# Swin transformer block: layer norms, windowed attention and an MLP

A Trainium2 kernel in raw Bass, and a series of changes to it. Each change is traced through the code, then its result is given.

The kernel processes four images of 32 channels as 128 partitions, in eight strips of eight image rows (512 columns each). For each strip the tensor engine centers x, forms variances, q, k and v, scores the eight windows, transposes the shifted scores, attends and projects. The scalar engine does the squares, `Ln`/`Exp` pairs, PSUM copies and `Gelu`, the vector engine adds the bias, finds maxima, divides and adds residuals, and GpSimd subtracts maxima, masks keys and scales the second norm. The engines run as separate queues that work on neighbouring strips at once. The eight PSUM banks (`S_PS` 0 to 3, `T_PS` 4 and 5, `X_PS` 6, `Y_PS` 7) are reused many times, and counting semaphores alone order the engines.

## The inputs

The reference program's inputs, by name, type and shape:

~~~text
x: float32 [4, 32, 64, 64]
L0_conv_ln1_g: float32 [32]
L0_conv_ln1_b: float32 [32]
L0_conv_qkv_w: float32 [96, 32]
L0_conv_qkv_b: float32 [96]
L0_conv_rpb: float32 [225, 4]
L0_conv_proj_w: float32 [32, 32]
L0_conv_proj_b: float32 [32]
L0_conv_ln2_g: float32 [32]
L0_conv_ln2_b: float32 [32]
L0_conv_fc1_w: float32 [128, 32]
L0_conv_fc1_b: float32 [128]
L0_conv_fc2_w: float32 [32, 128]
L0_conv_fc2_b: float32 [32]
~~~

## The kernel

This version passes the check below.

~~~python
from contextlib import ExitStack
import concourse.bass as bass
from concourse import mybir
def swin_block_kernel(nc, x, ln1_g, ln1_b, qkv_w, qkv_b, rpb, proj_w, proj_b,
                      ln2_g, ln2_b, fc1_w, fc1_b, fc2_w, fc2_b, out):
    fp32 = mybir.dt.float32
    ALU, ACT, AX = mybir.AluOpType, mybir.ActivationFunctionType, mybir.AxisListType
    B, C, H, W = x.shape
    WS = 8
    NT = WS * WS
    NH = rpb.shape[1]
    HD = C // NH
    G = B
    NW = W // WS
    TC = WS * W
    NCH = H // WS
    HID = fc1_w.shape[0]
    SIDE = 2 * WS - 1
    NU = 8 * NCH
    NSB = 6
    x_v = x.rearrange("b c h w -> (b c) (h w)")
    out_v = out.rearrange("b c h w -> (b c) (h w)")
    ctx = ExitStack()
    with ctx:
        def sb(name, shape, dt=fp32):
            return ctx.enter_context(nc.sbuf_tensor(name, shape, dt))
        def sem(name):
            return ctx.enter_context(nc.semaphore(name))
        x_sb = sb("x_sb", [128, NCH, TC])
        x1_sb = sb("x1_sb", [128, NCH, TC])
        h2_sb = sb("h2_sb", [128, NCH, TC])
        y_sb = sb("y_sb", [128, NCH, TC])
        hid = sb("hid", [128, 2, G, TC])
        sq1 = sb("sq1", [128, TC])
        rstd1 = sb("rstd1", [128, TC])
        sq2 = sb("sq2", [128, TC])
        rstd2 = sb("rstd2", [128, TC])
        h1 = sb("h1", [128, 2, NW, NT])
        q_sb = sb("q_sb", [128, 2, TC])
        k_sb = sb("k_sb", [128, TC])
        k_m = sb("k_m", [128, 2, NH, TC])
        v_blk = sb("v_blk", [128, 2, NW * G, 64])
        s_sb = sb("s_sb", [128, NSB, 2, NH, NT])
        mx = sb("mx", [128, 4, 2 * NH])
        pt = sb("pt", [128, 8, 2, 2, 128])
        den = sb("den", [128, 2, 256])
        att = sb("att", [128, TC])
        blank = sb("blank", [128, 128])
        ident = sb("ident", [128, 128])
        bmask = sb("bmask", [128, G, C])
        mean_m = sb("mean_m", [128, 128])
        cent_m = sb("cent_m", [128, 128])
        ones_h = sb("ones_h", [128, 2, 32])
        eps = sb("eps", [128, 1])
        sel = sb("sel", [128, G, NH])
        hmask = sb("hmask", [128, NH])
        raw_b = sb("raw_b", [NT, WS, WS * NH])
        bias_t = sb("bias_t", [128, NH, NT])
        vec_r = sb("vec_r", [9, C])
        vec_x = sb("vec_x", [9, G, C])
        vec = sb("vec", [128, 9])
        fc1_bc = sb("fc1_bc", [HID, 1])
        w_nat = sb("w_nat", [3 * C, C])
        w_rep = sb("w_rep", [3 * C, G, C])
        p_nat = sb("p_nat", [C, C])
        p_rep = sb("p_rep", [C, G, C])
        f1_nat = sb("f1_nat", [HID, C])
        f1_rep = sb("f1_rep", [HID, G, C])
        f2_nat = sb("f2_nat", [C, HID])
        raw_w = sb("raw_w", [128, 3, G, C])
        wqk = sb("wqk", [128, 2, 128])
        wv = sb("wv", [128, 2, G * 2, HD])
        wp = sb("wp", [128, G, C])
        f1_t = sb("f1_t", [128, HID])
        f1_s = sb("f1_s", [128, HID])
        f2_st = sb("f2_st", [HID, C])
        bq = sb("bq", [128, 4])
        bkm = sb("bkm", [128, NH])
        fb1 = sb("fb1", [HID, 1])
        ps = ctx.enter_context(nc.psum_tensor("ps", [128, 8, TC], fp32))
        S_PS = [ps[:, g, :] for g in range(G)]
        T_PS = [ps[:, 4, :], ps[:, 5, :]]
        X_PS, Y_PS = ps[:, 6, :], ps[:, 7, :]
        OD_PS = [S_PS[1], Y_PS]
        x_in = [sem(f"x_in{c}") for c in range(NCH)]
        w_in, late_in, bias_in = sem("w_in"), sem("late_in"), sem("bias_in")
        ident_ready, sel_ready, hmask_ready = sem("ident_ready"), sem("sel_ready"), sem("hmask_ready")
        const_ready, blank_v, blank_ready = sem("const_ready"), sem("blank_v"), sem("blank_ready")
        rep_ready, late_rep_ready = sem("rep_ready"), sem("late_rep_ready")
        setup_t, setup_v, setup_b = sem("setup_t"), sem("setup_v"), sem("setup_b")
        weights_ready, late_ready = sem("weights_ready"), sem("late_ready")
        centered1, squared1, var1_ready = sem("centered1"), sem("squared1"), sem("var1_ready")
        log1, rstd1_ready, h1_ready = sem("log1"), sem("rstd1_ready"), sem("h1_ready")
        q_ready, k_ready, q_copied, k_copied = sem("q_ready"), sem("k_ready"), sem("q_copied"), sem("k_copied")
        k_masked, v_ready, v_copied = sem("k_masked"), sem("v_ready"), sem("v_copied")
        scored, biased, maxed, shifted = sem("scored"), sem("biased"), sem("maxed"), sem("shifted")
        turned, expd = sem("turned"), sem("expd")
        attended, summed = sem("attended"), sem("summed")
        den_log, den_ready, divided = sem("den_log"), sem("den_ready"), sem("divided")
        projected, x1_ready = sem("projected"), sem("x1_ready")
        centered2, squared2, var2_ready = sem("centered2"), sem("squared2"), sem("var2_ready")
        log2, rstd2_ready, h2_ready = sem("log2"), sem("rstd2_ready"), sem("h2_ready")
        kept2, k_scaled = sem("kept2"), sem("k_scaled")
        hidden_ready, gelu_ready, down_ready, y_ready = sem("hidden_ready"), sem("gelu_ready"), sem("down_ready"), sem("y_ready")
        stored = sem("stored")
        block = ctx.enter_context(nc.Block())
        def there(c):
            return 0 <= c < NCH
        def unit(c, r, u):
            return 8 * c + 2 * r + u
        def unit_of(c, t, g):
            return 8 * c + 4 * t + g
        def low(c):
            return c == 0 or c % 2 == 1
        def first_bank(c):
            return 0 if low(c) else 3
        @block.sync
        def _(sp):
            def load_x(c):
                sp.dma_start(x_sb[:, c, :], x_v[:, TC * c:TC * (c + 1)]).then_inc(x_in[c], 16)
            def load_vector(row, vector, landed):
                n = vector.shape[0] // C
                sp.dma_start(vec_r[row:row + n, :], vector.rearrange("(n c) -> n c", c=C)).then_inc(landed, 16)
            load_x(0)
            sp.dma_start(p_nat[:, :], proj_w).then_inc(late_in, 16)
            sp.dma_start(f1_nat[:, :], fc1_w).then_inc(late_in, 16)
            sp.dma_start(f2_nat[:, :], fc2_w).then_inc(late_in, 16)
            for row, vector in ((5, proj_b), (6, ln2_g), (7, ln2_b), (8, fc2_b)):
                load_vector(row, vector, late_in)
            sp.dma_start(fc1_bc[:, :], fc1_b.rearrange("(p o) -> p o", o=1)).then_inc(late_in, 16)
            for c in range(1, NCH):
                load_x(c)
            for c in range(NCH - 1):
                sp.wait_ge(y_ready, c + 1)
                sp.dma_start(out_v[:, TC * c:TC * (c + 1)], y_sb[:, c, :]).then_inc(stored, 16)
            for half in range(2):
                cols = slice(TC * half // 2, TC * (half + 1) // 2)
                sp.wait_ge(y_ready, NCH + half)
                sp.dma_start(out_v[:, TC * (NCH - 1):][:, cols], y_sb[:, NCH - 1, cols]).then_inc(stored, 16)
            sp.wait_ge(stored, 16 * (NCH + 1))
        @block.gpsimd
        def _(pool):
            pool.memset(ident[:, :], 0.0).then_inc(ident_ready, 1)
            pool.wait_ge(ident_ready, 1)
            pool.affine_select(out=ident[:, :], in_=ident[:, :], compare_op=ALU.not_equal, fill=1.0,
                               base=0, pattern=[[-1, 128]], channel_multiplier=1).then_inc(ident_ready, 1)
            pool.memset(sel[:, :, :], 1.0).then_inc(sel_ready, 1)
            pool.wait_ge(sel_ready, 1)
            pool.affine_select(out=sel[:, :, :], in_=sel[:, :, :], compare_op=ALU.is_ge, fill=0.0,
                               base=0, pattern=[[-C, G], [-HD, NH]], channel_multiplier=1).then_inc(sel_ready, 1)
            pool.wait_ge(sel_ready, 2)
            pool.affine_select(out=sel[:, :, :], in_=sel[:, :, :], compare_op=ALU.is_ge, fill=0.0,
                               base=HD - 1, pattern=[[C, G], [HD, NH]], channel_multiplier=-1).then_inc(sel_ready, 1)
            for ny in range(WS):
                pool.dma_start(raw_b[WS * ny:WS * (ny + 1), :, :],
                               bass.AP(rpb.tensor, rpb.offset + ny * SIDE * NH,
                                       [[NH, WS], [SIDE * NH, WS], [1, WS * NH]])).then_inc(bias_in, 16)
            pool.wait_ge(hmask_ready, 1)
            def mask_keys(f):
                pool.wait_ge(k_copied, f + 1)
                if f >= 2:
                    pool.wait_ge(scored, 8 * (f - 1))
                for h in range(2, NH):
                    ins = pool.tensor_scalar(k_m[:, f % 2, h, :], k_sb[:, :], hmask[:, h:h + 1], 1.0,
                                             ALU.mult, ALU.mult)
                ins.then_inc(k_masked, 1)
            def subtract_max(c, t, g):
                n = unit_of(c, t, g)
                pool.wait_ge(maxed, n + 1)
                tile = s_sb[:, n % NSB, :, :, :].rearrange("p a h m -> p (a h) m")
                pool.tensor_tensor(tile, tile, mx[:, n % 4, :].unsqueeze(2).to_broadcast([128, 2 * NH, NT]),
                                   ALU.subtract).then_inc(shifted, 1)
            def norm2(p):
                pool.wait_ge(kept2, p + 1)
                pool.wait_ge(rstd2_ready, p + 1)
                pool.tensor_tensor(h2_sb[:, p, :], h2_sb[:, p, :], rstd2[:, :], ALU.mult).then_inc(h2_ready, 1)
            for c in range(-1, NCH + 2):
                f = c + 1
                if there(c):
                    for g in range(G):
                        subtract_max(c, 0, g)
                if there(c - 2):
                    norm2(c - 2)
                if there(c):
                    subtract_max(c, 1, 0)
                if f >= 1 and there(f):
                    mask_keys(f)
                if there(c):
                    for g in range(1, G):
                        subtract_max(c, 1, g)
        @block.scalar
        def _(act):
            act.dma_start(w_nat[:, :], qkv_w).then_inc(w_in, 16)
            act.dma_start(vec_r[0:1, :], ln1_g.rearrange("(n c) -> n c", c=C)).then_inc(w_in, 16)
            act.dma_start(vec_r[1:2, :], ln1_b.rearrange("(n c) -> n c", c=C)).then_inc(w_in, 16)
            act.dma_start(vec_r[2:5, :], qkv_b.rearrange("(n c) -> n c", c=C)).then_inc(w_in, 16)
            act.preload_act_table_set("natural_log_exp_and_others")
            def blank_values(b):
                act.wait_ge(blank_ready, 1)
                act.activation(v_blk[:, b, :, :].rearrange("p n k -> p (n k)"),
                               blank[:, :].unsqueeze(1).to_broadcast([128, NW * G // 2, 128]), ACT.Copy)\
                   .then_inc(blank_v, 1)
            blank_values(0)
            act.wait_ge(const_ready, 1)
            def exp_round(c, r):
                n = unit(c, r, 0)
                act.wait_ge(turned, n + 2)
                if n >= 8:
                    act.wait_ge(summed, n // 4 - 1)
                act.activation(pt[:, n % 8:n % 8 + 2, :, :, :].rearrange("p u a k n -> p (u a k n)"),
                               ps[:, 4:6, :].rearrange("p u n -> p (u n)"), ACT.Exp).then_inc(expd, 2)
            def square1(f):
                act.wait_ge(centered1, f + 1)
                if f >= 1:
                    act.wait_ge(var1_ready, f)
                act.activation(sq1[:, :], X_PS, ACT.Square).then_inc(squared1, 1)
            def inv_std1(f):
                act.wait_ge(var1_ready, f + 1)
                if f >= 1:
                    act.wait_ge(h1_ready, f)
                act.activation(rstd1[:, :], S_PS[0], ACT.Ln, bias=eps[:, :]).then_inc(log1, 1)
                act.wait_ge(log1, f + 1)
                act.activation(rstd1[:, :], rstd1[:, :], ACT.Exp, scale=-0.5).then_inc(rstd1_ready, 1)
            def copy_k(f):
                if f == 0:
                    act.wait_ge(weights_ready, 1)
                if f == 1:
                    act.wait_ge(late_ready, 1)
                act.wait_ge(k_ready, f + 1)
                if f >= 1:
                    act.wait_ge(k_masked, f)
                act.activation(k_sb[:, :], X_PS, ACT.Identity, bias=bq[:, 1:2]).then_inc(k_copied, 1)
                if f >= 2:
                    act.wait_ge(scored, 8 * (f - 1))
                if f >= 1:
                    for h in range(2):
                        ins = act.activation(k_m[:, f % 2, h, :], X_PS, ACT.Identity, bias=bkm[:, h:h + 1],
                                             scale=hmask[:, h:h + 1])
                    ins.then_inc(k_scaled, 1)
            def copy_q(f):
                act.wait_ge(q_ready, f + 1)
                if f >= 2:
                    act.wait_ge(scored, 8 * (f - 1))
                act.activation(q_sb[:, f % 2, :], S_PS[0 if f else 1], ACT.Identity, bias=bq[:, 0:1], scale=HD ** -0.5)\
                   .then_inc(q_copied, 1)
            def copy_v(f):
                act.wait_ge(v_ready, f + 1)
                if f < 2:
                    act.wait_ge(blank_v, f + 1)
                if f >= 2:
                    act.wait_ge(attended, 2 * (f - 1))
                for hh in range(2):
                    r = slice(NT * hh, NT * (hh + 1))
                    dst = v_blk[r, f % 2, :, 16:48].rearrange("p w (k e) -> p w k e", e=16)
                    dst = dst[:, :, ::-1, HD * hh:HD * (hh + 1)]
                    src = (S_PS[1] if f else T_PS[0])[r].rearrange("p (w k d) -> p w k d", k=2, d=HD)
                    ins = act.activation(dst, src, ACT.Copy)
                ins.then_inc(v_copied, 1)
            def inv_den(c, t):
                n = 2 * c + t
                act.wait_ge(summed, n + 1)
                if n >= 2:
                    act.wait_ge(divided, n - 1)
                act.activation(den[:, t, :], OD_PS[t][:, 256:512], ACT.Ln).then_inc(den_log, 1)
                act.wait_ge(den_log, n + 1)
                act.activation(den[:, t, :], den[:, t, :], ACT.Exp, scale=-1.0).then_inc(den_ready, 1)
            def square2(p):
                act.wait_ge(kept2, p + 1)
                if p >= 1:
                    act.wait_ge(var2_ready, p)
                act.activation(sq2[:, :], h2_sb[:, p, :], ACT.Square).then_inc(squared2, 1)
            def log_var2(p):
                act.wait_ge(var2_ready, p + 1)
                if p >= 1:
                    act.wait_ge(h2_ready, p)
                act.activation(rstd2[:, :], Y_PS, ACT.Ln, bias=eps[:, :]).then_inc(log2, 1)
            def inv_std2(p):
                act.wait_ge(log2, p + 1)
                act.activation(rstd2[:, :], rstd2[:, :], ACT.Exp, scale=-0.5).then_inc(rstd2_ready, 1)
            def gelu(c):
                if c == 0:
                    act.wait_ge(late_ready, 1)
                act.wait_ge(hidden_ready, c + 1)
                if c >= 2:
                    act.wait_ge(down_ready, c - 1)
                shared = 3 - first_bank(c)
                for images in (slice(shared, shared + 1), slice(0, 3) if low(c) else slice(1, 4)):
                    banks = slice(first_bank(c) + images.start, first_bank(c) + images.stop)
                    act.activation(hid[:, c % 2, images, :].rearrange("p g n -> p (g n)"),
                                   ps[:, banks, :].rearrange("p g n -> p (g n)"),
                                   ACT.Gelu, bias=fb1[:, :]).then_inc(gelu_ready, 1)
            for c in range(-1, NCH + 2):
                f, p = c + 1, c - 1
                if there(f):
                    square1(f)
                if c == 0:
                    blank_values(1)
                if there(p - 1):
                    log_var2(p - 1)
                if there(p):
                    exp_round(p, 3)
                if there(f):
                    inv_std1(f)
                if c >= 1 and there(c):
                    copy_v(c)
                if there(p - 1):
                    inv_std2(p - 1)
                if there(p):
                    inv_den(p, 1)
                if p == NCH - 1:
                    act.preload_act_table_set("gelu_and_others")
                    gelu(0)
                    act.preload_act_table_set("natural_log_exp_and_others")
                if there(c):
                    exp_round(c, 0)
                    exp_round(c, 1)
                if there(f):
                    copy_k(f)
                    if f == 0:
                        copy_q(f)
                        copy_v(f)
                if there(c):
                    inv_den(c, 0)
                if f >= 1 and there(f):
                    copy_q(f)
                if there(p):
                    square2(p)
                if there(c):
                    exp_round(c, 2)
            act.preload_act_table_set("gelu_and_others")
            for c in range(1, NCH):
                gelu(c)
        @block.vector
        def _(dve):
            dve.memset(blank[:, :], 0.0).then_inc(blank_ready, 1)
            dve.memset(eps[:, :], 1e-5)
            dve.memset(ones_h[:, :, :], 0.0)
            dve.memset(bmask[:, :, :], 0.0).then_inc(setup_v, 1)
            dve.wait_ge(setup_v, 1)
            for g in range(G):
                dve.memset(bmask[C * g:C * (g + 1), g, :], 1.0)
            for hh in range(2):
                for hp in range(2):
                    h = 2 * hp + hh
                    ins = dve.memset(ones_h[NT * hh:NT * (hh + 1), hp, HD * h:HD * (h + 1)], 1.0)
            ins.then_inc(setup_v, 1)
            dve.wait_ge(setup_v, 2)
            bm = bmask[:, :, :].rearrange("p g c -> p (g c)")
            dve.tensor_scalar(mean_m[:, :], bm, 1.0 / C, None, ALU.mult).then_inc(setup_v, 1)
            dve.wait_ge(setup_v, 3)
            dve.wait_ge(ident_ready, 2)
            dve.tensor_tensor(cent_m[:, :], ident[:, :], mean_m[:, :], ALU.subtract).then_inc(const_ready, 1)
            dve.wait_ge(sel_ready, 3)
            dve.reduce_sum(hmask[:, :], sel[:, :, :].rearrange("p g h -> p h g"), AX.X).then_inc(hmask_ready, 1)
            def bcast(ap, n):
                return ap.unsqueeze(1).to_broadcast([n, G, C])
            dve.wait_ge(w_in, 16 * 4)
            dve.tensor_copy(w_rep[:, :, :], bcast(w_nat[:, :], 3 * C))
            dve.tensor_copy(vec_x[0:5, :, :], bcast(vec_r[0:5, :], 5)).then_inc(rep_ready, 1)
            def set_up_weights():
                dve.wait_ge(setup_t, 1)
                dve.tensor_copy(vec[:, 0:5], T_PS[0][:, 0:5])
                for s in range(3):
                    ins = dve.tensor_tensor(raw_w[:, s, :, :], bcast(T_PS[0][:, 128 + C * s:128 + C * (s + 1)], 128),
                                            bmask[:, :, :], ALU.mult)
                ins.then_inc(setup_b, 1)
                dve.wait_ge(setup_b, 1)
                raw = raw_w[:, :, :, :].rearrange("p s g c -> p s (g c)")
                dve.tensor_scalar(wqk[:, :, :], raw[:, 0:2, :], vec[:, 0:1], None, ALU.mult)
                dve.tensor_scalar(wv[:, :, :, :].rearrange("p v k d -> p k v d"),
                                  raw[:, 2, :].rearrange("p (k v d) -> p k v d", v=2, d=HD), vec[:, 0:1], None,
                                  ALU.mult).then_inc(setup_b, 1)
                dve.wait_ge(setup_t, 2)
                dve.tensor_scalar(bq[:, 0:1], T_PS[1][:, 0:1], vec[:, 2:3], HD ** -0.5, ALU.add, ALU.mult)
                dve.tensor_scalar(bq[:, 1:2], T_PS[1][:, 1:2], vec[:, 3:4], None, ALU.add)
                dve.tensor_scalar(bq[:, 2:3], T_PS[1][:, 2:3], vec[:, 4:5], None, ALU.add).then_inc(weights_ready, 1)
            def spread_late():
                dve.wait_ge(late_in, 16 * 8)
                dve.tensor_copy(p_rep[:, :, :], bcast(p_nat[:, :], C))
                dve.tensor_copy(f1_rep[:, :, :], bcast(f1_nat[:, :], HID))
                dve.tensor_copy(vec_x[:, :, :], bcast(vec_r[:, :], 9)).then_inc(late_rep_ready, 1)
            def set_up_late():
                dve.wait_ge(setup_t, 3)
                dve.tensor_copy(vec[:, 5:9], Y_PS[:, 5:9])
                dve.tensor_tensor(wp[:, :, :], bcast(Y_PS[:, 32:64], 128), bmask[:, :, :], ALU.mult)
                dve.tensor_copy(f1_t[:, :], Y_PS[:, 128:256])
                dve.tensor_copy(f2_st[:, :], Y_PS[:, 64:96]).then_inc(setup_b, 1)
                dve.wait_ge(setup_b, 3)
                dve.tensor_scalar(f1_s[:, :], f1_t[:, :], vec[:, 6:7], None, ALU.mult)
                dve.tensor_scalar(bkm[:, :], hmask[:, :], bq[:, 1:2], None, ALU.mult)
            def mask_first_keys():
                dve.wait_ge(k_copied, 1)
                dve.wait_ge(hmask_ready, 1)
                for h in range(NH):
                    ins = dve.tensor_scalar(k_m[:, 0, h, :], k_sb[:, :], hmask[:, h:h + 1], 1.0, ALU.mult, ALU.mult)
                ins.then_inc(k_masked, 1)
            def set_up_table():
                dve.wait_ge(bias_in, 16 * WS)
                table = raw_b[:, :, :].rearrange("p y (x h) -> p h (y x)", h=NH)
                for ab in range(2):
                    dve.tensor_copy(bias_t[NT * ab:NT * (ab + 1), :, :], table[:, :, ::-1])
            def set_up_late_biases():
                dve.wait_ge(setup_t, 4)
                dve.tensor_scalar(fb1[:, :], Y_PS[:, 1:2], fc1_bc[:, :], None, ALU.add)
                dve.tensor_scalar(bq[:, 3:4], Y_PS[:, 0:1], vec[:, 5:6], None, ALU.add).then_inc(late_ready, 1)
                dve.wait_ge(late_ready, 1)
            def add_bias(c, t, g):
                n = unit_of(c, t, g)
                dve.wait_ge(scored, n + 1)
                if n >= NSB:
                    dve.wait_ge(turned, n - NSB + 1)
                dve.tensor_tensor(s_sb[:, n % NSB, :, :, :].rearrange("p a h m -> p a (h m)"),
                                  S_PS[g].rearrange("p (a k) -> p a k", a=2),
                                  bias_t[:, :, :].rearrange("p h m -> p (h m)").unsqueeze(1)
                                  .to_broadcast([128, 2, NH * NT]), ALU.add).then_inc(biased, 1)
            def find_max(c, t, g):
                n = unit_of(c, t, g)
                dve.wait_ge(biased, n + 1)
                if n >= 4:
                    dve.wait_ge(shifted, n - 3)
                dve.reduce_max(mx[:, n % 4, :], s_sb[:, n % NSB, :, :, :].rearrange("p a h m -> p (a h) m"), AX.X)\
                   .then_inc(maxed, 1)
            def norm1(f):
                dve.wait_ge(rstd1_ready, f + 1)
                if f >= 2:
                    dve.wait_ge(q_ready, f - 1)
                    dve.wait_ge(v_ready, f - 1)
                dve.tensor_tensor(h1[:, f % 2, :, :].rearrange("p w (i j) -> p w i j", i=WS),
                                  X_PS.rearrange("p (i w j) -> p w i j", i=WS, j=WS),
                                  rstd1[:, :].rearrange("p (i w j) -> p w i j", i=WS, j=WS),
                                  ALU.mult).then_inc(h1_ready, 1)
            def divide(c, t):
                n = 2 * c + t
                dve.wait_ge(attended, n + 1)
                dve.wait_ge(den_ready, n + 1)
                if t == 0 and c >= 1:
                    dve.wait_ge(projected, c)
                dst = att[:, :].rearrange("p (i w j) -> p w i j", i=WS, j=WS)[:, 4 * t:4 * (t + 1)]
                dve.tensor_tensor(dst, OD_PS[t][:, 0:256].rearrange("p (w i j) -> p w i j", w=4, i=WS),
                                  den[:, t, :].rearrange("p (w i j) -> p w i j", w=4, i=WS),
                                  ALU.mult).then_inc(divided, 1)
            def residual(p):
                dve.wait_ge(projected, p + 1)
                dve.scalar_tensor_tensor(out=x1_sb[:, p, :], in0=Y_PS, scalar=bq[:, 3:4], in1=x_sb[:, p, :],
                                         op0=ALU.add, op1=ALU.add).then_inc(x1_ready, 1)
            def keep2(p):
                dve.wait_ge(centered2, p + 1)
                dve.tensor_copy(h2_sb[:, p, :], Y_PS).then_inc(kept2, 1)
            set_up_weights()
            spread_late()
            for c in range(-1, NCH + 1):
                f, p = c + 1, c - 1
                if there(c):
                    for g in range(G):
                        add_bias(c, 0, g)
                        find_max(c, 0, g)
                if there(f):
                    norm1(f)
                if there(p):
                    divide(p, 1)
                if there(c):
                    for g in range(2):
                        add_bias(c, 1, g)
                        find_max(c, 1, g)
                if there(p):
                    residual(p)
                if there(c):
                    add_bias(c, 1, 2)
                    find_max(c, 1, 2)
                    add_bias(c, 1, 3)
                    divide(c, 0)
                    find_max(c, 1, 3)
                if there(p):
                    keep2(p)
                if c == -1:
                    set_up_late()
                    set_up_table()
                    mask_first_keys()
                    set_up_late_biases()
            def add_y(n, bank, c, cols):
                dve.wait_ge(down_ready, n + 1)
                dve.scalar_tensor_tensor(out=y_sb[:, c, cols], in0=ps[:, bank, cols], scalar=vec[:, 8:9],
                                         in1=x1_sb[:, c, cols], op0=ALU.add, op1=ALU.add).then_inc(y_ready, 1)
            for c in range(NCH - 1):
                add_y(c, 7 if c else 4, c, slice(0, TC))
            add_y(NCH - 1, 7, NCH - 1, slice(0, TC // 2))
            add_y(NCH, 6, NCH - 1, slice(TC // 2, TC))
        @block.tensor
        def _(pe):
            def set_up_weights():
                pe.wait_ge(rep_ready, 1)
                pe.transpose(T_PS[0][:, 0:5], vec_x[0:5, :, :].rearrange("p g c -> p (g c)"), ident[0:5, 0:5])
                pe.transpose(T_PS[0][:, 128:128 + 3 * C], w_rep[:, :, :].rearrange("p g c -> p (g c)"),
                             ident[0:3 * C, 0:3 * C]).then_inc(setup_t, 1)
            def set_up_biases():
                pe.wait_ge(setup_b, 1)
                for s in range(3):
                    ins = pe.matmul(T_PS[1][:, s:s + 1], raw_w[:, s, :, :].rearrange("p g c -> p (g c)"), vec[:, 1:2],
                                    start=True, stop=True)
                ins.then_inc(setup_t, 1)
            def keep_warm(n):
                for _ in range(n):
                    pe.matmul(T_PS[0][:, 0:128], blank[:, :], blank[:, :], start=True, stop=True)
            def set_up_late():
                pe.wait_ge(late_rep_ready, 1)
                pe.transpose(Y_PS[:, 0:9], vec_x[:, :, :].rearrange("p g c -> p (g c)"), ident[0:9, 0:9])
                pe.transpose(Y_PS[:, 32:64], p_rep[:, :, :].rearrange("p g c -> p (g c)"), ident[0:C, 0:C])
                pe.transpose(Y_PS[:, 64:96], f2_nat[:, :], ident[0:C, 0:C])
                pe.transpose(Y_PS[:, 128:256], f1_rep[:, :, :].rearrange("p g c -> p (g c)"), ident[:, :])\
                  .then_inc(setup_t, 1)
            def set_up_late_biases():
                pe.wait_ge(setup_b, 3)
                pe.wait_ge(weights_ready, 1)
                pe.matmul(Y_PS[:, 0:1], wp[:, :, :].rearrange("p g c -> p (g c)"), bq[:, 2:3], start=True, stop=True)
                pe.matmul(Y_PS[:, 1:2], f1_t[0:C, :], vec[0:C, 7:8], start=True, stop=True).then_inc(setup_t, 1)
            def straight(out, w, rhs):
                for r in (0, 64):
                    ins = pe.matmul(out[r:r + 64, :], w[r:r + 64, r:r + 64], rhs[r:r + 64, :], start=True, stop=True,
                                    tile_position=(r, r))
                return ins
            def crossed(out, w, rhs):
                for r in (0, 64):
                    ins = pe.matmul(out[64 - r:128 - r, :], w[r:r + 64, r:r + 64], rhs[r:r + 64, :], start=True,
                                    stop=True, tile_position=(r, 64 - r))
                return ins
            def wait_center1(f):
                pe.wait_ge(x_in[f], 16)
                if f >= 1:
                    pe.wait_ge(k_copied, f)
                if f >= 2:
                    pe.wait_ge(k_scaled, f - 1)
            def center1(f):
                crossed(X_PS, cent_m, x_sb[:, f, :]).then_inc(centered1, 1)
            def variance1(f):
                pe.wait_ge(squared1, f + 1)
                if f >= 1:
                    pe.wait_ge(biased, unit_of(f - 1, 0, 0) + 1)
                pe.matmul(S_PS[0], mean_m[:, :], sq1[:, :], start=True, stop=True).then_inc(var1_ready, 1)
            def wait_k(f):
                pe.wait_ge(h1_ready, f + 1)
                if f == 0:
                    pe.wait_ge(setup_b, 2)
            def make_k(f):
                straight(X_PS, wqk[:, 1, :], h1[:, f % 2, :, :].rearrange("p w n -> p (w n)")).then_inc(k_ready, 1)
            def wait_q(f):
                if f >= 1:
                    pe.wait_ge(biased, unit_of(f - 1, 1, 0) + 1)
            def make_q(f):
                straight(S_PS[0 if f else 1], wqk[:, 0, :], h1[:, f % 2, :, :].rearrange("p w n -> p (w n)"))\
                    .then_inc(q_ready, 1)
            def make_v(f):
                if f >= 1:
                    pe.wait_ge(biased, unit_of(f, 0, 1) + 1)
                for w in range(NW):
                    for hh in range(2):
                        ins = pe.matmul((S_PS[1] if f else T_PS[0])[NT * hh:NT * (hh + 1), NT * w:NT * (w + 1)], h1[:, f % 2, w, :],
                                        wv[:, hh, :, :].rearrange("p k d -> p (k d)"), start=True, stop=True,
                                        tile_position=(0, NT * hh))
                ins.then_inc(v_ready, 1)
            def score(c, t):
                if t == 0:
                    pe.wait_ge(q_copied, c + 1)
                    pe.wait_ge(k_masked, c + 1)
                    if c >= 1:
                        pe.wait_ge(k_scaled, c)
                        pe.wait_ge(divided, 2 * (c - 1) + 1)
                    else:
                        pe.wait_ge(log1, 1)
                else:
                    pe.wait_ge(v_copied, c + 1)
                    if there(c + 1):
                        pe.wait_ge(log1, c + 2)
                n = unit_of(c, t, 0)
                if n:
                    pe.wait_ge(biased, n)
                for pr in range(2):
                    for ab in range(2):
                        w = 4 * t + 2 * pr + ab
                        for g in range(G):
                            ins = pe.matmul(S_PS[g][NT * ab:NT * (ab + 1), 256 * pr:256 * (pr + 1)],
                                            q_sb[C * g:C * (g + 1), c % 2, NT * w:NT * (w + 1)],
                                            k_m[C * g:C * (g + 1), c % 2, :, NT * w:NT * (w + 1)],
                                            start=True, stop=True, tile_position=(C * g, NT * ab))
                            if pr == 1 and ab == 1:
                                ins.then_inc(scored, 1)
            def turn(c, r):
                for u in range(2):
                    n = unit(c, r, u)
                    pe.wait_ge(shifted, n + 1)
                    if n >= 2:
                        pe.wait_ge(expd, n - 1)
                    else:
                        pe.wait_ge(v_copied, 1)
                    for pr in range(2):
                        for hp in range(2):
                            i = 2 * pr + hp
                            ins = pe.transpose(T_PS[u][:, 128 * i:128 * (i + 1)],
                                               s_sb[:, n % NSB, pr, 2 * hp:2 * hp + 2, :].rearrange("p h m -> p (h m)"),
                                               ident[:, :])
                    ins.then_inc(turned, 1)
            def attend(c, t):
                pe.wait_ge(expd, 8 * c + 4 * t + 4)
                pe.wait_ge(v_copied, c + 1)
                if t == 0:
                    pe.wait_ge(biased, unit_of(c, 1, 1) + 1)
                elif c == 0:
                    pe.wait_ge(late_ready, 1)
                else:
                    pe.wait_ge(log2, c)
                for wl in range(4):
                    pr, ab = wl // 2, wl % 2
                    for hp in range(2):
                        for g in range(G):
                            ins = pe.matmul(OD_PS[t][C * g:C * (g + 1), NT * wl:NT * (wl + 1)],
                                            v_blk[:, c % 2, G * (4 * t + wl) + g, 32 * (1 - hp):32 * (2 - hp)],
                                            pt[:, (4 * t + g) % 8, pr, hp, NT * ab:NT * (ab + 1)],
                                            start=(hp == 0), stop=(hp == 1), tile_position=(0, C * g))
                ins.then_inc(attended, 1)
                for hp in range(2):
                    for g in range(G):
                        ins = pe.matmul(OD_PS[t][C * g:C * (g + 1), 256:512], ones_h[:, hp, :],
                                        pt[:, (4 * t + g) % 8, :, hp, :], start=(hp == 0), stop=(hp == 1),
                                        tile_position=(0, C * g))
                ins.then_inc(summed, 1)
            def wait_project(p):
                pe.wait_ge(divided, 2 * p + 2)
            def project(p):
                crossed(Y_PS, wp[:, :, :].rearrange("p g c -> p (g c)"), att).then_inc(projected, 1)
            def wait_center2(p):
                pe.wait_ge(x1_ready, p + 1)
            def center2(p):
                crossed(Y_PS, cent_m, x1_sb[:, p, :]).then_inc(centered2, 1)
            def wait_variance2(p):
                pe.wait_ge(squared2, p + 1)
            def variance2(p):
                straight(Y_PS, mean_m, sq2).then_inc(var2_ready, 1)
            def up(c):
                pe.wait_ge(h2_ready, c + 1)
                if c == 0:
                    pe.wait_ge(late_ready, 1)
                    pe.wait_ge(biased, NU)
                    pe.wait_ge(divided, 2 * NCH - 1)
                elif c == 1:
                    pe.wait_ge(gelu_ready, 2)
                else:
                    pe.wait_ge(gelu_ready, 2 * c - 1)
                if c == 2:
                    pe.wait_ge(y_ready, 1)
                    pe.wait_ge(k_copied, NCH)
                    pe.wait_ge(k_scaled, NCH - 1)
                for g in range(G):
                    ins = pe.matmul(ps[:, first_bank(c) + g, :], f1_s[C * g:C * (g + 1), :],
                                    h2_sb[C * g:C * (g + 1), c, :], start=True, stop=True, tile_position=(C * g, 0))
                ins.then_inc(hidden_ready, 1)
            def down(c, bank, cols):
                pe.wait_ge(gelu_ready, 2 * (c + 1))
                if c == 0:
                    pe.wait_ge(expd, NU)
                elif c == 1:
                    pe.wait_ge(log2, NCH)
                elif bank == 7:
                    pe.wait_ge(y_ready, c)
                for g in range(G):
                    to = C * (g ^ 2)
                    ins = pe.matmul(ps[to:to + C, bank, cols], f2_st[:, :], hid[:, c % 2, g, cols],
                                    start=True, stop=True, tile_position=(0, to))
                ins.then_inc(down_ready, 1)
            pe.wait_ge(blank_ready, 1)
            keep_warm(8)
            pe.wait_ge(const_ready, 1)
            set_up_weights()
            wait_center1(0)
            center1(0)
            set_up_biases()
            keep_warm(1)
            variance1(0)
            keep_warm(3)
            set_up_late()
            wait_k(0)
            make_k(0)
            make_q(0)
            make_v(0)
            set_up_late_biases()
            for c in range(NCH + 2):
                f, p = c + 1, c - 1
                if there(c):
                    score(c, 0)
                if there(f):
                    wait_center1(f)
                if there(p - 1):
                    wait_variance2(p - 1)
                    variance2(p - 1)
                if there(f):
                    center1(f)
                if there(p):
                    turn(p, 3)
                if there(f):
                    variance1(f)
                if c >= 1 and there(c):
                    make_v(c)
                if p == NCH - 1:
                    up(0)
                if there(p):
                    attend(p, 1)
                if there(c):
                    turn(c, 0)
                    score(c, 1)
                    turn(c, 1)
                if there(f):
                    wait_k(f)
                if there(p):
                    wait_project(p)
                if there(f):
                    make_k(f)
                if there(p):
                    project(p)
                if there(c):
                    attend(c, 0)
                if there(f):
                    wait_q(f)
                if there(p):
                    wait_center2(p)
                if there(f):
                    make_q(f)
                if there(p):
                    center2(p)
                if p == NCH - 1:
                    down(0, 4, slice(0, TC))
                if there(c):
                    turn(c, 2)
            up(1)
            for c in range(1, NCH - 1):
                up(c + 1)
                down(c, 7, slice(0, TC))
            down(NCH - 1, 7, slice(0, TC // 2))
            down(NCH - 1, 6, slice(TC // 2, TC))
_INS = ['x', 'L0_conv_ln1_g', 'L0_conv_ln1_b', 'L0_conv_qkv_w', 'L0_conv_qkv_b', 'L0_conv_rpb', 'L0_conv_proj_w',
        'L0_conv_proj_b', 'L0_conv_ln2_g', 'L0_conv_ln2_b', 'L0_conv_fc1_w', 'L0_conv_fc1_b', 'L0_conv_fc2_w',
        'L0_conv_fc2_b']
def kernel(**inputs):
    import numpy as _np
    import concourse.bacc as _bacc
    from concourse import mybir as _mybir
    from concourse.bass_utils import run_bass_kernel_spmd as _run
    nc = _bacc.Bacc("TRN2", target_bir_lowering=False, num_devices=1)
    arrays, args = {}, []
    for name in _INS:
        a = _np.ascontiguousarray(inputs[name])
        arrays[f"in_{name}_dram"] = a
        args.append(nc.dram_tensor(f"in_{name}_dram", a.shape, _mybir.dt.from_np(a.dtype), kind="ExternalInput").ap())
    shape = _np.shape(inputs['x'])
    args.append(nc.dram_tensor("out_0_dram", shape, _mybir.dt.float32, kind="ExternalOutput").ap())
    swin_block_kernel(nc, *args)
    r = _run(nc, [arrays], core_ids=[0])
    return r.results[0]["out_0_dram"]
~~~

## The check

Each version is built for the chip and then run in the instruction-level simulator with its race detector on. The run must end, and the outputs must be finite and agree with the reference within bounds. A version can fail by a data race (a PSUM bank conflict among them), a semaphore race, a deadlock, NaN or inf, wrong values, a read of memory that it has not written, or a refusal by the build. The simulator fills memory that was never written with NaN and refuses most reads of bytes that still belong to an earlier tile.

## Change 1, to the kernel above

~~~diff
--- before.py
+++ after.py
@@ -589,8 +589,6 @@
                     pe.wait_ge(shifted, n + 1)
                     if n >= 2:
                         pe.wait_ge(expd, n - 1)
-                    else:
-                        pe.wait_ge(v_copied, 1)
                     for pr in range(2):
                         for hp in range(2):
                             i = 2 * pr + hp
~~~

The change removes the `pe.wait_ge(v_copied, 1)` that the first two units of `turn` made before their transposes into `T_PS`. Two things are to be checked: whether the waits that remain order `copy_v(0)`'s read of `T_PS[0]` before the first transposes of `turn(0, 0)`, and whether the set-up reads of `T_PS[1]` by the vector engine end before the second unit writes that bank.

`copy_v(0)` is the last call of the scalar engine's iteration `c = -1`, and the next entry in its queue is `square1(1)`. The tensor engine's iteration `c = 0` issues `score(0, 0)`, `center1(1)`, `variance1(1)` and then `turn(0, 0)`. `variance1(1)` holds at `pe.wait_ge(squared1, f + 1)`, that is `squared1` at 2, and `square1(1)` makes the second increment. The Trainium skill's PSUM page states that the ScalarE and VectorE queues are strict FIFO, so this increment stands behind both reads of `T_PS[0]` in `copy_v(0)`. The transposes therefore follow those reads.

The vector engine reads `T_PS[1]` in three `tensor_scalar` calls that fill `bq[:, 0:1]` to `bq[:, 2:3]`, and the third increments `weights_ready`. Before its loop the tensor engine passes `pe.wait_ge(weights_ready, 1)` in `set_up_late_biases`, so bank 5 is free when the second unit writes it. The vector reads of `T_PS[0]` end before `setup_b` is 1, which `set_up_biases` waited for. `v_blk` keeps its guard, the `v_copied` wait in `attend`.

Verdict: it passes the check.

Result: the version passed the check.

## Change 2, to the kernel above

~~~diff
--- before.py
+++ after.py
@@ -253,7 +253,7 @@
                     r = slice(NT * hh, NT * (hh + 1))
                     dst = v_blk[r, f % 2, :, 16:48].rearrange("p w (k e) -> p w k e", e=16)
                     dst = dst[:, :, ::-1, HD * hh:HD * (hh + 1)]
-                    src = (S_PS[1] if f else T_PS[0])[r].rearrange("p (w k d) -> p w k d", k=2, d=HD)
+                    src = S_PS[1 if f else 0][r].rearrange("p (w k d) -> p w k d", k=2, d=HD)
                     ins = act.activation(dst, src, ACT.Copy)
                 ins.then_inc(v_copied, 1)
             def inv_den(c, t):
@@ -383,6 +383,7 @@
                 dve.wait_ge(setup_t, 3)
                 dve.tensor_copy(vec[:, 5:9], Y_PS[:, 5:9])
                 dve.tensor_tensor(wp[:, :, :], bcast(Y_PS[:, 32:64], 128), bmask[:, :, :], ALU.mult)
+                dve.reciprocal(sq2[:, 0:128], cent_m[:, :])
                 dve.tensor_copy(f1_t[:, :], Y_PS[:, 128:256])
                 dve.tensor_copy(f2_st[:, :], Y_PS[:, 64:96]).then_inc(setup_b, 1)
                 dve.wait_ge(setup_b, 3)
@@ -465,11 +466,10 @@
                 if there(p):
                     residual(p)
                 if there(c):
-                    add_bias(c, 1, 2)
-                    find_max(c, 1, 2)
-                    add_bias(c, 1, 3)
+                    for g in range(2, G):
+                        add_bias(c, 1, g)
+                        find_max(c, 1, g)
                     divide(c, 0)
-                    find_max(c, 1, 3)
                 if there(p):
                     keep2(p)
                 if c == -1:
@@ -551,9 +551,11 @@
             def make_v(f):
                 if f >= 1:
                     pe.wait_ge(biased, unit_of(f, 0, 1) + 1)
+                else:
+                    pe.wait_ge(log1, 1)
                 for w in range(NW):
                     for hh in range(2):
-                        ins = pe.matmul((S_PS[1] if f else T_PS[0])[NT * hh:NT * (hh + 1), NT * w:NT * (w + 1)], h1[:, f % 2, w, :],
+                        ins = pe.matmul(S_PS[1 if f else 0][NT * hh:NT * (hh + 1), NT * w:NT * (w + 1)], h1[:, f % 2, w, :],
                                         wv[:, hh, :, :].rearrange("p k d -> p (k d)"), start=True, stop=True,
                                         tile_position=(0, NT * hh))
                 ins.then_inc(v_ready, 1)
@@ -565,7 +567,7 @@
                         pe.wait_ge(k_scaled, c)
                         pe.wait_ge(divided, 2 * (c - 1) + 1)
                     else:
-                        pe.wait_ge(log1, 1)
+                        pe.wait_ge(v_copied, 1)
                 else:
                     pe.wait_ge(v_copied, c + 1)
                     if there(c + 1):
~~~

The change moves the first strip's v from `T_PS[0]` to `S_PS[0]` with new waits in `make_v` and `score`, adds a reciprocal of `cent_m` into `sq2`, and runs `find_max(c, 1, 3)` before `divide(c, 0)`. Two things are to be checked: whether `S_PS[0]` passes in order from `inv_std1(0)` through `copy_v(0)` to `score(0, 0)`, and whether the reciprocals in `sq2` reach no output.

`variance1(0)` writes `S_PS[0]`, and the `Ln` of `inv_std1(0)` reads it and increments `log1`. `make_v(0)` now waits for `log1` at 1, then fills all 128 partitions and 512 columns of the bank. `v_ready` at 1 releases `copy_v(0)`, whose second activation increments `v_copied`, and `score(0, 0)` waits for `v_copied` at 1. `copy_v(0)` needs only `blank_v`, `v_ready` and the copies of k and q before it, all fed by set-up work ahead of `score(0, 0)`. The bank passes in order and no circle forms.

`cent_m` is zero between images, so some reciprocals are not finite. They land in columns 0 to 127 of `sq2`, which only `variance2` reads, after `squared2`. `square2(0)` rewrites all 512 columns first. It waits for `kept2` at 1, given by `keep2(0)`, which stands behind `set_up_late` in the vector queue.

The moved `find_max(c, 1, 3)` has `n = 8c + 7` and waits for `shifted` at `8c + 4`. `subtract_max(c, 0, 3)` gives that count without `divide(c, 0)`.

Verdict: it passes the check.

Result: the version passed the check.

## Change 3, on top of change 2

This one passes the check and is taken as given; a later change starts from it.

~~~diff
--- before.py
+++ after.py
@@ -383,7 +383,7 @@
                 dve.wait_ge(setup_t, 3)
                 dve.tensor_copy(vec[:, 5:9], Y_PS[:, 5:9])
                 dve.tensor_tensor(wp[:, :, :], bcast(Y_PS[:, 32:64], 128), bmask[:, :, :], ALU.mult)
-                dve.reciprocal(sq2[:, 0:128], cent_m[:, :])
+                dve.tensor_scalar(sq2[:, 0:128].bitcast(mybir.dt.int32), cent_m[:, :].bitcast(mybir.dt.int32), 1, None, ALU.arith_shift_right)
                 dve.tensor_copy(f1_t[:, :], Y_PS[:, 128:256])
                 dve.tensor_copy(f2_st[:, :], Y_PS[:, 64:96]).then_inc(setup_b, 1)
                 dve.wait_ge(setup_b, 3)
@@ -591,8 +591,6 @@
                     pe.wait_ge(shifted, n + 1)
                     if n >= 2:
                         pe.wait_ge(expd, n - 1)
-                    else:
-                        pe.wait_ge(v_copied, 1)
                     for pr in range(2):
                         for hp in range(2):
                             i = 2 * pr + hp
~~~

## Change 4, on top of change 2

~~~diff
--- before.py
+++ after.py
@@ -591,8 +591,6 @@
                     pe.wait_ge(shifted, n + 1)
                     if n >= 2:
                         pe.wait_ge(expd, n - 1)
-                    else:
-                        pe.wait_ge(v_copied, 1)
                     for pr in range(2):
                         for hp in range(2):
                             i = 2 * pr + hp
~~~

The change removes the `pe.wait_ge(v_copied, 1)` before the first two units of `turn`, in a version that keeps the first strip's v in `S_PS[0]`. Two things are to be checked: whether the waits that remain order every earlier access to `T_PS[0]` and `T_PS[1]` before `turn(0, 0)` writes them, and whether `copy_v(0)` ends its read of `S_PS[0]` before `score(0, 0)` overwrites it.

The tensor engine writes `T_PS[0]` with its set-up transposes and with `keep_warm`, and its matmuls complete in program order. The vector engine reads bank 4 into `vec` and `raw_w`, ending with the increment that makes `setup_b` 1, and `set_up_biases` waits for it. It reads bank 5 into three columns of `bq`, ending with `weights_ready` at 1, and `set_up_late_biases` waits for it. The scalar engine first reads either bank in `exp_round(0, 0)`, behind `turned` at 2, because this version's `copy_v(0)` reads `S_PS[0]`. All earlier accesses are closed before `turn(0, 0)`.

`copy_v(0)` reads `S_PS[0]` with two activations, partitions 0 to 63 and then 64 to 127. `ins.then_inc(v_copied, 1)` hangs on the second, and the scalar queue is strict FIFO. `score(0, 0)` takes the branch `pe.wait_ge(v_copied, 1)` before its first matmul into bank 0, so both reads are over by then. The same wait stands ahead of `turn(0, 0)` in the tensor program, so the removed line asked for a count already reached.

Verdict: it passes the check.

Result: the version passed the check.

## Change 5, on top of change 1

~~~diff
--- before.py
+++ after.py
@@ -253,7 +253,7 @@
                     r = slice(NT * hh, NT * (hh + 1))
                     dst = v_blk[r, f % 2, :, 16:48].rearrange("p w (k e) -> p w k e", e=16)
                     dst = dst[:, :, ::-1, HD * hh:HD * (hh + 1)]
-                    src = (S_PS[1] if f else T_PS[0])[r].rearrange("p (w k d) -> p w k d", k=2, d=HD)
+                    src = S_PS[1 if f else 0][r].rearrange("p (w k d) -> p w k d", k=2, d=HD)
                     ins = act.activation(dst, src, ACT.Copy)
                 ins.then_inc(v_copied, 1)
             def inv_den(c, t):
@@ -551,9 +551,11 @@
             def make_v(f):
                 if f >= 1:
                     pe.wait_ge(biased, unit_of(f, 0, 1) + 1)
+                else:
+                    pe.wait_ge(log1, 1)
                 for w in range(NW):
                     for hh in range(2):
-                        ins = pe.matmul((S_PS[1] if f else T_PS[0])[NT * hh:NT * (hh + 1), NT * w:NT * (w + 1)], h1[:, f % 2, w, :],
+                        ins = pe.matmul(S_PS[1 if f else 0][NT * hh:NT * (hh + 1), NT * w:NT * (w + 1)], h1[:, f % 2, w, :],
                                         wv[:, hh, :, :].rearrange("p k d -> p (k d)"), start=True, stop=True,
                                         tile_position=(0, NT * hh))
                 ins.then_inc(v_ready, 1)
@@ -565,7 +567,7 @@
                         pe.wait_ge(k_scaled, c)
                         pe.wait_ge(divided, 2 * (c - 1) + 1)
                     else:
-                        pe.wait_ge(log1, 1)
+                        pe.wait_ge(v_copied, 1)
                 else:
                     pe.wait_ge(v_copied, c + 1)
                     if there(c + 1):
~~~

The change moves the first strip's v from `T_PS[0]` to `S_PS[0]`, makes `make_v(0)` wait on `log1`, and makes `score(0, 0)` wait on `v_copied` instead of `log1`. Two things are to be checked: whether `copy_v(0)` has read `S_PS[0]` before `score(0, 0)` overwrites it, and whether `inv_std1(0)` has read the variance there before `make_v(0)` writes.

`copy_v(0)` waits for `v_ready` at 1, so it reads what the 16 matmuls of `make_v(0)` left in `S_PS[0]`: two halves of 64 partitions, eight windows of 64 columns, the whole bank. Its second activation increments `v_copied`. `score(0, 0)` now holds at `pe.wait_ge(v_copied, 1)` before it writes any of banks 0 to 3. The inputs of `copy_v(0)` are `blank_v`, `v_ready` and the earlier `copy_k(0)` and `copy_q(0)`, all served by set-up code ahead of `score(0, 0)`. The read comes first, and the wait can be met.

`variance1(0)` puts the variance into the same bank. The `Ln` of `inv_std1(0)` reads it and increments `log1`, and `make_v(0)` waits for `log1` at 1 before its first matmul, so the variance has been consumed.

The first units of `turn` have no `v_copied` wait here. `T_PS[0]` no longer holds v, and the vector engine's reads of banks 4 and 5 end before `setup_b` at 1 and `weights_ready` at 1, both awaited in set-up.

Verdict: it passes the check.

Result: the version passed the check.

## Change 6, on top of change 3

~~~diff
--- before.py
+++ after.py
@@ -567,7 +567,7 @@
                         pe.wait_ge(k_scaled, c)
                         pe.wait_ge(divided, 2 * (c - 1) + 1)
                     else:
-                        pe.wait_ge(v_copied, 1)
+                        pe.wait_ge(log1, 1)
                 else:
                     pe.wait_ge(v_copied, c + 1)
                     if there(c + 1):
~~~

The change makes the first call of `score` wait for `log1` to reach 1 where it waited for `v_copied` to reach 1. Two things are to be checked: whether `copy_v(0)` has finished reading `S_PS[0]` before `score(0, 0)` writes that bank, and whether the remaining waits order the earlier accesses to `T_PS` before the first transposes of `turn(0, 0)`.

`make_v(0)` leaves v in `S_PS[0]`, and `copy_v(0)` reads that bank on the scalar engine, partitions 0 to 63 first. `score(0, 0)` starts by writing `S_PS[0]`, partitions 0 to 63, columns 0 to 255. Its waits are `q_copied` at 1, `k_masked` at 1 and `log1` at 1. `q_copied` comes from `copy_q(0)`, the call just ahead of `copy_v(0)` in the scalar queue. `k_masked` comes from the vector engine after `k_copied`, given by the earlier `copy_k(0)`, and `log1` comes from the still earlier `inv_std1(0)`. The tensor engine is thus ordered after `copy_q(0)` but not after `copy_v(0)`. A matmul can write bank 0 in quadrants 0 and 1 while the activation reads them, which the Trainium skill's PSUM page describes as a bank collision that hardware does not arbitrate. The scores may also replace v before it is copied.

At `T_PS` the order holds: the vector reads end before `setup_b` at 1 and `weights_ready` at 1, both awaited in set-up, and the scalar engine reads these banks only after `turned`. The race is in `S_PS[0]`.

Verdict: it fails with a data race.

Result: the version failed with a data race.

~~~text
PsumBankConflict: PSUM bank conflict (core 0): PE WRITE(ps) and the earlier Activation READ(ps) both use PSUM bank 0, partitions 0-31, and nothing orders them: the earlier instruction is Activation instruction #11 and engine PE is only synchronized with Activation instructions through #10. Two engines may not access one 2048-byte PSUM bank within the same 32-partition quadrant at the same time, reads included and whether or not their bytes overlap (here partitions 0-63 on Activation and 0-63 on PE): the bank is one single-ported RAM per partition and the hardware does not arbitrate. On trn2 the NEFF runs to completion and NRT reports TRAINIUM_NC_ERROR_TYPE_PSUM_COLLISION (NRT_EXEC_COMPLETED_WITH_ERR, code 1004), a colliding read can return corrupted data and a colliding Activation or DVE write is mostly dropped; measured for every pairing of a PE write, an Activation read or write and a DVE read or write in one block, clean across quadrants and across banks. Order the two with a semaphore wait, or put them on different banks. (neuron-cc's scheduler fences such pairs, in a pass concourse does not run; Tile serializes the accesses to each PSUM bank.)
[cut]
~~~
